# A change to a kernel

A Trainium2 kernel in Tile for eight cores. Each change is traced through the code before it is run; then its result is given, and at the end why.

## The inputs

From the reference program:

~~~python
kernel_name = 'mk_macaron_d1_jaxref_r8_a850a0'
_drawn_inputs = setup_float32
def setup_float32(seed: int=0):
    np.random.seed(seed)
    _w = jnp.asarray
    def _L0_attn_setup():
        import jax, jax.numpy as jnp
        import numpy as np
        D_MODEL = 128
        NUM_HEADS = 16
        HEAD_DIM = D_MODEL // NUM_HEADS
        ALPHA = 1.0
        key = jax.random.key(0)
        ks = jax.random.split(key, 9)
        B, T, D = (2, 256, D_MODEL)
        s = 1.0 / np.sqrt(D)
        inp = {'x': jax.random.normal(ks[0], (B, T, D), dtype=jnp.float32), 'Wq': jax.random.uniform(ks[1], (D, D), jnp.float32, -s, s), 'bq': jax.random.uniform(ks[2], (D,), jnp.float32, -s, s), 'Wk': jax.random.uniform(ks[3], (D, D), jnp.float32, -s, s), 'bk': jax.random.uniform(ks[4], (D,), jnp.float32, -s, s), 'Wv': jax.random.uniform(ks[5], (D, D), jnp.float32, -s, s), 'bv': jax.random.uniform(ks[6], (D,), jnp.float32, -s, s), 'Wo': jax.random.uniform(ks[7], (D, D), jnp.float32, -s, s), 'bo': jax.random.uniform(ks[8], (D,), jnp.float32, -s, s)}
        return inp
    _L0_attn_in = _L0_attn_setup()
    def _L0_ffn_setup():
        import jax, jax.numpy as jnp
        import numpy as np
        B, T, D, E, K = (2, 256, 128, 8, 2)
        H = 2 * D
        key = jax.random.key(0)
        ks = jax.random.split(key, 5)
        s = 0.02
        return {'x': jax.random.normal(ks[0], (B, T, D), jnp.float32), 'Wr': jax.random.normal(ks[1], (D, E), jnp.float32) * s, 'br': jnp.zeros((E,), jnp.float32), 'W1': jax.random.normal(ks[2], (E, D, H), jnp.float32) * s, 'b1': jnp.zeros((E, H), jnp.float32), 'W2': jax.random.normal(ks[3], (E, H, D), jnp.float32) * s, 'b2': jnp.zeros((E, D), jnp.float32)}
    _L0_ffn_in = _L0_ffn_setup()
    _d = {'L0_attn_x': _L0_attn_in['x'], 'L0_attn_Wq': _L0_attn_in['Wq'], 'L0_attn_bq': _L0_attn_in['bq'], 'L0_attn_Wk': _L0_attn_in['Wk'], 'L0_attn_bk': _L0_attn_in['bk'], 'L0_attn_Wv': _L0_attn_in['Wv'], 'L0_attn_bv': _L0_attn_in['bv'], 'L0_attn_Wo': _L0_attn_in['Wo'], 'L0_attn_bo': _L0_attn_in['bo'], 'L0_ffn_Wr': _L0_ffn_in['Wr'], 'L0_ffn_br': _L0_ffn_in['br'], 'L0_ffn_W1': _L0_ffn_in['W1'], 'L0_ffn_b1': _L0_ffn_in['b1'], 'L0_ffn_W2': _L0_ffn_in['W2'], 'L0_ffn_b2': _L0_ffn_in['b2']}
    _x0 = _d['L0_attn_x']
    _d['L0_attn_x'] = jax.random.normal(jax.random.fold_in(jax.random.key(0), 1), (32, 256, 128), dtype=_x0.dtype)
    del _x0
    return _d
def setup_float32(seed=0):
    import zlib
    import numpy as np
    out = dict(_drawn_inputs(seed))
    spreads = {'L0_ffn_br': (0.0, 0.1), 'L0_ffn_b1': (0.0, 0.555), 'L0_ffn_b2': (0.0, 0.1)}
    factors = {'L0_attn_bq': 8.0, 'L0_attn_bk': 8.0}
    for name, (base, spread) in spreads.items():
        noise = np.random.default_rng([zlib.crc32(name.encode()), seed]).standard_normal(out[name].shape)
        drawn = base * np.exp(spread * noise) if base else spread * noise
        out[name] = jnp.asarray(drawn.astype(out[name].dtype))
    for name, factor in factors.items():
        out[name] = (out[name] * factor).astype(out[name].dtype)
    return out
def setup_inputs():
    return {k: jnp.asarray(v).astype(jnp.bfloat16) for k, v in setup_float32(0).items()}
~~~

## The kernel

This version passes the check below.

~~~python
import numpy as np
import ml_dtypes
import concourse.bass as bass
from concourse import mybir
F32 = mybir.dt.float32
BF = mybir.dt.bfloat16
ACTF = mybir.ActivationFunctionType
ALU = mybir.AluOpType
NB = 4
E = 8
H = 16
PAD = 2.0 ** 127
GROUPS = [list(range(8))]
ACT_EXPERTS = (4, 5, 6, 7)
DVE_EXPERTS = (0, 1, 2, 3)
BY_PE = ((1, 0), (1, 1), (2, 2), (2, 3))
def input_shard_spec():
    return {"L0_attn_x": (("core_a", "core_b", "hbm"), None, None)}
def _consts():
    i = np.arange(256)
    q = np.zeros((32, 256), np.float32)
    k = np.zeros((32, 256), np.float32)
    q[16], k[16] = -i, 1.0
    q[17], k[17] = 1.0, i
    for r, blk in enumerate([1, 2, 3, 4, 5, 6, 7, 9, 10, 11, 12, 13, 14, 15]):
        q[18 + r] = np.where(i // 16 < blk, -30000.0, 0.0)
        k[18 + r] = np.where(i // 16 == blk, 1.0, 0.0)
    ident = np.eye(128, dtype=np.float32)
    return np.concatenate([ident, np.tile(q, (4, 1)), np.tile(k, (4, 1))], axis=1).astype(ml_dtypes.bfloat16)
def _expert_rows():
    return np.repeat(np.eye(E, dtype=np.float32), 128, axis=1).astype(ml_dtypes.bfloat16)
class Bank:
    def __init__(self, tc):
        self.tc = tc
        self.first = None
    def mm(self, out, lhsT, rhs):
        nc = self.tc.nc
        first = self.first is None
        ins = nc.tensor.matmul(out, lhsT, rhs, start=first, stop=True, skip_group_check=True)
        if first:
            self.first = ins
        else:
            self.tc.add_manual_dep(
                ins.ins, self.first.ins.name,
                mybir.DependencyInfo(mybir.DependencyClass.NoSync, mybir.DependencyReason.DATA),
                reason="bank clear first")
        return ins
def run(*gens):
    live = [[0.0, k, g, w] for k, (g, w) in enumerate(gens)]
    while live:
        live.sort(key=lambda r: (r[0], r[1]))
        r = live[0]
        try:
            next(r[2])
            r[0] += r[3]
        except StopIteration:
            live.remove(r)
def kernel(tc, ins, outs):
    nc = tc.nc
    out = outs[0]
    x_in = ins["L0_attn_x"]
    ET = mybir.EngineType
    import contextlib
    with contextlib.ExitStack() as st:
        cpool = st.enter_context(tc.sbuf_pool(name="const", bufs=1))
        wpool = st.enter_context(tc.sbuf_pool(name="work", bufs=2))
        ps = st.enter_context(tc.psum_pool(name="ps", bufs=1))
        tags = {}
        def small(shape, dt, name):
            tags[name] = tags.get(name, 0) + 1
            return wpool.tile(shape, dt, name=name, tag=f"{name}_{tags[name]}", bufs=1)
        def ring(shape, dt, name, bufs):
            return wpool.tile(shape, dt, name=name, tag=name, bufs=bufs)
        def bank(shape, dt, name, tag):
            return ps.tile(shape, dt, name=name, tag=tag, bufs={"a": 1, "w": 2, "S": 4, "acc": 1}[tag])
        xb = cpool.tile([128, NB, 2, 128], BF, name="xb")
        xv = x_in.rearrange("b (p t) d -> p b t d", t=2)
        cst_d = nc.inline_tensor(_consts(), name="csts")
        cst = cpool.tile([128, 640], BF, name="cst")
        ident = cst[:, 0:128]
        posq = cst[:, 128:384]
        posk = cst[:, 384:640]
        erow_d = nc.inline_tensor(_expert_rows(), name="erows")
        erow = cpool.tile([E, E * 128], BF, name="erow")
        Wr = ins["L0_ffn_Wr"]
        wr_raw = cpool.tile([128, E], BF, name="wr_raw")
        wr_b = cpool.tile([128, E], BF, name="wr_b")
        wrf = cpool.tile([128, E], F32, name="wrf")
        wr_hi = cpool.tile([128, E], BF, name="wr_hi")
        wr_lo = cpool.tile([128, E], BF, name="wr_lo")
        W1 = ins["L0_ffn_W1"]
        w1_raw = cpool.tile([128, E, 256], BF, name="w1_raw")
        w1_b = cpool.tile([128, E, 256], BF, name="w1_b")
        w1 = cpool.tile([128, E, 256], BF, name="w1")
        w2 = cpool.tile([128, E, 2, 128], BF, name="w2")
        b2 = cpool.tile([E, 128], BF, name="b2")
        wn = cpool.tile([128, 4, 128], BF, name="wn")
        bn = cpool.tile([128, 3], BF, name="bn")
        bo = cpool.tile([1, 128], BF, name="bo")
        blk = st.enter_context(tc.block(name="body", schedule_with_timeline_sim=True))
        nc.sync.dma_start(out=xb[:], in_=xv)
        nc.scalar.dma_start(out=cst[:, 0:128], in_=cst_d[:, 0:128])
        nc.gpsimd.dma_start(out=wr_b[0:127], in_=Wr[127:128, :].partition_broadcast(127))
        nc.scalar.dma_start(out=wr_raw[0:127], in_=Wr[0:127, :])
        nc.sync.dma_start(out=w1_raw[0:127], in_=W1[:, 0:127, :].rearrange("e d h -> d e h"))
        nc.gpsimd.dma_start(out=wr_hi[127:128], in_=ins["L0_ffn_br"][None, :])
        nc.scalar.dma_start(out=w1_b[0:127], in_=W1[:, 127, :].partition_broadcast(127))
        nc.sync.dma_start(out=erow[:], in_=erow_d[:, :])
        nc.sync.dma_start(out=w1[127:128], in_=ins["L0_ffn_b1"][None, :, :])
        for k, nm in enumerate("qkvo"):
            (nc.gpsimd if k < 2 else nc.sync).dma_start(out=wn[:, k], in_=ins["L0_attn_W" + nm][:, :])
        for k, nm in enumerate("qkv"):
            nc.sync.dma_start(out=bn[:, k:k + 1], in_=ins["L0_attn_b" + nm][:, None])
        nc.sync.dma_start(out=w2[:], in_=ins["L0_ffn_W2"].rearrange("e (k p) d -> p e k d", p=128))
        nc.sync.dma_start(out=b2[:], in_=ins["L0_ffn_b2"][:, :])
        nc.sync.dma_start(out=bo[:], in_=ins["L0_attn_bo"][None, :])
        nc.sync.dma_start(out=cst[:, 128:640], in_=cst_d[:, 128:640])
        ones1 = cpool.tile([1, 128], BF, name="ones1")
        eps = cpool.tile([128, 1], F32, name="eps")
        nc.vector.memset(eps[:], 1e-5)
        nc.vector.memset(ones1[:], 1.0)
        nc.vector.memset(wr_lo[:], 0.0)
        nc.scalar.preload_act_table_set("natural_log_exp_and_others")
        xh_all = cpool.tile([128, 12, 2, 128], BF, name="xh_all")
        nc.vector.memset(xh_all[:, :, :, 127:128], 1.0)
        lg_all = cpool.tile([128, 16, 14], F32, name="lg_all")
        nc.vector.memset(lg_all[:], PAD)
        v_all = cpool.tile([128, NB, 2, H, 9], BF, name="v_all")
        wq = cpool.tile([128, 4, 128], BF, name="wq")
        wk = cpool.tile([128, 2, 128], BF, name="wk")
        wv = cpool.tile([128, 128], BF, name="wv")
        wo = cpool.tile([128, 128], BF, name="wo")
        nc.gpsimd.memset(wq[:], 0.0)
        nc.gpsimd.memset(wk[:], 0.0)
        for b in range(NB):
            nc.gpsimd.memset(v_all[:, b, :, :, 8:9], 1.0)
        routed = {}
        cnt = {"xh": 0, "m": 0}
        def router_weights():
            nc.vector.tensor_tensor(wrf[0:127], wr_raw[0:127], wr_b[0:127], ALU.subtract)
            nc.vector.tensor_copy(wr_hi[0:127], wrf[0:127])
            nc.vector.tensor_tensor(wr_lo[0:127], wrf[0:127], wr_hi[0:127], ALU.subtract)
        def attn_weights():
            weff = cpool.tile([128, 3, 128], BF, name="weff")
            c127 = cpool.tile([128, 3], F32, name="c127")
            nc.vector.tensor_copy(c127[:], wn[:, 0:3, 127])
            for k in range(3):
                nc.gpsimd.tensor_scalar(weff[:, k, 0:127], wn[:, k, 0:127], c127[:, k:k + 1], None, ALU.subtract)
            nc.vector.tensor_copy(weff[:, :, 127], bn[:])
            yield
            pt = bank([128, 4, 128], BF, "pt_w", "S")
            for k in range(3):
                nc.tensor.transpose(pt[:, k], weff[:, k], ident)
            nc.tensor.transpose(pt[:, 3], wn[:, 3], ident)
            src = pt.rearrange("p k (g m d) -> p k g m d", g=4, m=4)
            wq5 = wq.rearrange("p v (g m d) -> p v g m d", g=4, m=4)
            wk5 = wk.rearrange("p v (g m d) -> p v g m d", g=4, m=4)
            for mp in range(4):
                nc.vector.tensor_copy(wq5[:, mp, :, mp % 2], src[:, 0, :, mp])
            for s in range(2):
                nc.vector.tensor_copy(wk5[:, s, :, 0:2], src[:, 1, :, 2 * s:2 * s + 2])
            nc.scalar.copy(wv[:], pt[:, 2])
            nc.scalar.copy(wo[:], pt[:, 3])
            yield
        def layernorm(x, nm, nb=1, fast=False, tag="a"):
            stt = small([128, nb, 2, 6], F32, f"bnst{nb}")
            mv = small([128, nb, 2, 2], F32, f"mv{nb}")
            for b in range(nb):
                for t in range(2):
                    nc.vector.bn_stats(stt[:, b, t], x[:, b, t])
                for t in range(2):
                    nc.vector.bn_aggr(mv[:, b, t], stt[:, b, t])
            rs = small([128, nb, 2], F32, f"rs{nb}")
            nc.scalar.activation(rs[:], mv[:, :, :, 1], ACTF.Ln, bias=eps[:], scale=1.0)
            nc.scalar.activation(rs[:], rs[:], ACTF.Exp, scale=-0.5)
            nm_ = small([128, nb, 1], F32, f"nmr{nb}")
            nc.vector.scalar_tensor_tensor(nm_[:], mv[:, :, 0, 0:1], -1.0, rs[:, :, 0:1], ALU.mult, ALU.mult)
            xTs = []
            for b in range(nb):
                xh = xh_all[:, cnt["xh"]]
                cnt["xh"] += 1
                if nm == "a" or fast:
                    nc.scalar.activation(xh[:, 0, 0:127], x[:, b, 0, 0:127], ACTF.Identity, bias=nm_[:, b], scale=rs[:, b, 0:1])
                else:
                    nc.gpsimd.tensor_scalar(xh[:, 0, 0:127], x[:, b, 0, 0:127], rs[:, b, 0:1], nm_[:, b], ALU.mult, ALU.add)
                (nc.gpsimd if nb > 1 and not fast else nc.vector).tensor_scalar(xh[:, 1, 0:127], x[:, b, 1, 0:127], mv[:, b, 1, 0:1], rs[:, b, 1:2], ALU.subtract, ALU.mult)
                pt = bank([128, 2, 128], BF, "pt_x", tag)
                for t in (1, 0):
                    nc.tensor.transpose(pt[:, t], xh[:, t], ident)
                xT = small([128, 256], BF, "xT")
                if fast and b:
                    nc.scalar.copy(xT[:], pt.rearrange("p t d -> p (t d)"))
                elif nm == "a":
                    nc.vector.tensor_copy(xT.rearrange("p (d t) -> p t d", t=2), pt[:])
                else:
                    nc.vector.tensor_copy(xT[:], pt.rearrange("p t d -> p (t d)"))
                xTs.append(xT)
            return xTs
        def router(xTs, tag):
            nb = len(xTs)
            n = 2 * nb
            lp = bank([128, n, E], F32, "lp", tag)
            bk = Bank(tc)
            for b, xT in enumerate(xTs):
                for t in range(2):
                    bk.mm(lp[:, 2 * b + t], xT[:, bass.ts(t, 128)], wr_hi[:])
                    bk.mm(lp[:, 2 * b + t], xT[:, bass.ts(t, 128)], wr_lo[:])
            lg = lg_all[:, 2 * cnt["m"]:2 * cnt["m"] + n]
            cnt["m"] += nb
            nc.vector.tensor_copy(lg[:, :, 0:E], lp[:])
            m8 = small([128, n, 8], F32, f"m8{nb}")
            rep = small([128, n, 14], F32, f"rep{nb}")
            for t in range(n):
                nc.vector.max(m8[:, t], lg[:, t, 0:E])
            d = small([128, n, E], F32, f"dl{nb}")
            nc.vector.tensor_tensor(d[:], lg[:, :, 0:E], m8[:, :, 0:1].to_broadcast([128, n, E]), ALU.subtract)
            ex = small([128, n, E], F32, f"ex{nb}")
            nc.scalar.activation(ex[:], d[:], ACTF.Exp)
            nc.vector.memset(m8[:, :, 2:8], PAD)
            for t in range(n):
                nc.vector.match_replace(rep[:, t], m8[:, t], lg[:, t], -PAD)
            em = small([128, n, E], F32, f"em{nb}")
            nc.vector.scalar_tensor_tensor(em[:], rep[:, :, 0:E], -PAD, ex[:], ALU.is_equal, ALU.mult)
            sm = small([128, n], F32, f"sm{nb}")
            nc.vector.reduce_sum(sm[:], em[:], axis=mybir.AxisListType.X)
            rc = small([128, n], F32, f"rc{nb}")
            nc.vector.reciprocal(rc[:], sm[:])
            gt = small([128, n, E], BF, f"gt{nb}")
            nc.vector.scalar_tensor_tensor(gt[:], em[:], 0.5, rc[:].unsqueeze(2).to_broadcast([128, n, E]), ALU.mult, ALU.mult)
            gp = bank([E, n, 128], BF, "gp", tag)
            for t in range(n):
                nc.tensor.transpose(gp[:, t], gt[:, t], ident)
            gT = small([E, n * 128], BF, f"gT{nb}")
            if nb > 1 and tag == "S":
                nc.scalar.copy(gT[:], gp.rearrange("e t p -> e (t p)"))
            else:
                nc.vector.tensor_copy(gT[:], gp.rearrange("e t p -> e (t p)"))
            return gT
        def spread_dma(gT, nb):
            gd = nc.dram_tensor(f"gd{cnt['m']}", [E, 256 * nb], BF)
            nc.sync.dma_start(out=gd[:, :], in_=gT[:])
            Gs = []
            for b in range(nb):
                G = small([128, E, 256], BF, "G")
                nc.sync.dma_start(out=G[:], in_=gd[:, bass.ts(b, 256)].partition_broadcast(128))
                Gs.append(G)
            return Gs
        def route(keys, x, fast=False, tag="a"):
            nb = len(keys)
            xTs = layernorm(x, "f", nb, fast, tag)
            yield
            if fast:
                router_weights()
            gT = router(xTs, tag)
            Gs = [None] * nb if keys[0] in BY_PE else spread_dma(gT, nb)
            for b, key in enumerate(keys):
                routed[key] = (xTs[b], gT[:, bass.ts(b, 256)], Gs[b])
            yield
        n_act = len(ACT_EXPERTS)
        e0 = ACT_EXPERTS[0]
        def ffn(key, x, xo):
            xT, gT, G = routed.pop(key)
            gx = small([128, n_act, 256], BF, "gx")
            if G is None:
                G = small([128, 4, 256], BF, "Gpe")
                for e in (0, 4, 2, 6):
                    gp = bank([128, 2, 256], F32, "gb", "w")
                    for k in range(2):
                        nc.tensor.matmul(gp[:, k], erow[:, bass.ts(e + k, 128)], gT, start=True, stop=True)
                    if e < 4:
                        nc.scalar.copy(G[:, e:e + 2], gp[:])
                    else:
                        nc.vector.tensor_tensor(gx[:, e - e0:e - e0 + 2], gp[:], xT[:].unsqueeze(1).to_broadcast([128, 2, 256]), ALU.mult)
            else:
                nc.vector.tensor_tensor(gx[:, 0:2], G[:, e0:e0 + 2], xT[:].unsqueeze(1).to_broadcast([128, 2, 256]), ALU.mult)
                for k in range(2, n_act):
                    nc.gpsimd.tensor_tensor(gx[:, k], G[:, e0 + k], xT[:], ALU.mult)
            yield
            acc = bank([128, 2, 128], F32, "acc", "acc")
            bk = Bank(tc)
            for t in range(2):
                bk.mm(acc[:, t], gT[:, bass.ts(t, 128)], b2[:])
            order = (0, 4, 1, 5, 2, 6, 3, 7)
            pend = []
            def second(e, hd):
                for k in range(2):
                    for t in range(2):
                        bk.mm(acc[:, t], hd[:, k, bass.ts(t, 128)], w2[:, e, k])
            for e in order:
                hp = bank([128, 2, 256], F32, "hp", "w")
                on_act = e in ACT_EXPERTS
                rhs = gx[:, e - e0] if on_act else xT[:]
                for k in range(2):
                    nc.tensor.matmul(hp[:, k], w1[:, e, bass.ts(k, 128)], rhs, start=True, stop=True)
                hd = ring([128, 2, 256], BF, "hd", 10)
                if on_act:
                    nc.scalar.activation(hd[:], hp[:], ACTF.Relu)
                else:
                    nc.vector.scalar_tensor_tensor(hd[:], hp[:], 0.0, G[:, e].unsqueeze(1).to_broadcast([128, 2, 256]), ALU.max, ALU.mult)
                pend.append((e, hd))
                if len(pend) > 2:
                    second(*pend.pop(0))
                yield
            for p in pend:
                second(*p)
            nc.vector.tensor_tensor(xo, acc[:], x, ALU.add)
            yield
        qkv = {}
        def attn_pre(b, x):
            (xT,) = layernorm(x, "a", tag="S")
            yield
            q = small([128, 4, 256], BF, "q")
            kk = small([128, 2, 256], BF, "kk")
            for s in range(2):
                qp = bank([128, 2, 256], F32, "qp", "S")
                for k in range(2):
                    nc.tensor.matmul(qp[:, k], wq[:, 2 * s + k], xT[:], start=True, stop=True)
                nc.vector.scalar_tensor_tensor(q[:, 2 * s:2 * s + 2], qp[:], 0.35355339059327373, posq.unsqueeze(1).to_broadcast([128, 2, 256]), ALU.mult, ALU.add)
                yield
                if s == 0:
                    kp = bank([128, 2, 256], F32, "kp", "S")
                    for k in range(2):
                        nc.tensor.matmul(kp[:, k], wk[:, k], xT[:], start=True, stop=True)
                    nc.vector.tensor_tensor(kk[:], kp[:], posk.unsqueeze(1).to_broadcast([128, 2, 256]), ALU.add)
                    yield
            vp = bank([128, 2, 128], F32, "vp", "S")
            va = v_all[:, b]
            for t in range(2):
                nc.tensor.matmul(vp[:, t], xT[:, bass.ts(t, 128)], wv[:], start=True, stop=True)
            nc.scalar.copy(va[:, :, :, 0:8], vp.rearrange("p t (h d) -> p t h d", d=8))
            qkv[b] = (q, kk, va)
            yield
        pvs = {}
        def attn_sm(b):
            q, kk, va = qkv[b]
            p0s = {}
            p1s = {}
            for s in range(2):
                for g2 in (0, 2):
                    sps = [bank([128, 2, 256], F32, "sp", "S") for _ in range(2)]
                    for m in range(2):
                        for k, sp in enumerate(sps):
                            gs = slice(32 * (g2 + k), 32 * (g2 + k) + 32)
                            nc.tensor.matmul(sp[:, m], kk[gs, s, 0:128], q[gs, 2 * s + m], start=True, stop=True)
                    for k, sp in enumerate(sps):
                        p0 = ring([128, 2, 256], BF, "p0", 16)
                        nc.scalar.activation(p0[:], sp[:], ACTF.Exp)
                        nc.gpsimd.affine_select(p0[:, :, 0:128], p0[:, :, 0:128], [[0, 2], [1, 128]], ALU.is_ge, 0.0, base=0, channel_multiplier=-1)
                        p0s[(s, g2 + k)] = p0
                        yield
            for g2 in (0, 2):
                sps = [bank([128, 4, 128], F32, "sp1", "S") for _ in range(2)]
                for mp in range(4):
                    for k, sp in enumerate(sps):
                        gs = slice(32 * (g2 + k), 32 * (g2 + k) + 32)
                        nc.tensor.matmul(sp[:, mp], kk[gs, mp // 2, 128:256], q[gs, mp, 128:256], start=True, stop=True)
                for k, sp in enumerate(sps):
                    p1 = ring([128, 4, 128], BF, "p1", 8)
                    nc.scalar.activation(p1[:], sp[:], ACTF.Exp)
                    nc.gpsimd.affine_select(p1[:], p1[:], [[0, 4], [1, 128]], ALU.is_ge, 0.0, base=0, channel_multiplier=-1)
                    p1s[g2 + k] = p1
                    yield
            qkv[b] = (p0s, p1s, va)
        def attn_pv(b, tag):
            p0s, p1s, va = qkv.pop(b)
            pv = bank([128, 2, H, 9], F32, "pv", tag)
            pvs[b] = pv
            bk = Bank(tc)
            for s in range(2):
                for g in range(4):
                    for m in range(2):
                        h = 4 * g + 2 * s + m
                        for t in range(2):
                            bk.mm(pv[:, t, h], p0s[(s, g)][:, m, bass.ts(t, 128)], va[:, 0, h])
            for g in range(4):
                for mp in range(4):
                    h = 4 * g + mp
                    bk.mm(pv[:, 1, h], p1s[g][:, mp], va[:, 1, h])
            yield
        def attn_post(b, x, xo, tag):
            pv = pvs.pop(b)
            rc = small([128, 2, H], F32, "rcd")
            nc.vector.reciprocal(rc[:], pv[:, :, :, 8])
            o = small([128, 2, 128], BF, "o")
            for t in range(2):
                nc.vector.tensor_tensor(o[:, t].rearrange("p (h d) -> p h d", d=8), pv[:, t, :, 0:8], rc[:, t].unsqueeze(2).to_broadcast([128, H, 8]), ALU.mult)
            yield
            op = bank([128, 2, 128], BF, "op", tag)
            for t in range(2):
                nc.tensor.transpose(op[:, t], o[:, t], ident)
            oT = small([128, 256], BF, "oT")
            nc.vector.tensor_copy(oT.rearrange("p (t d) -> p t d", t=2), op.rearrange("p b (d t) -> p t b d", t=2))
            yp = bank([128, 2, 128], F32, "yp", tag)
            bk2 = Bank(tc)
            for t in range(2):
                bk2.mm(yp[:, t], oT[:, bass.ts(t, 128)], wo[:])
                bk2.mm(yp[:, t], ones1[:], bo[:])
            nc.vector.tensor_tensor(xo, yp[:], x, ALU.add)
            yield
        x1 = cpool.tile([128, NB, 2, 128], F32, name="x1")
        x2 = cpool.tile([128, NB, 2, 128], F32, name="x2")
        x3 = [cpool.tile([128, 256], BF, name=f"x3_{b}") for b in range(NB)]
        every = [cpool.tile([128, 8, 256], BF, name=f"ev{b}") for b in range(NB)]
        ov = out.rearrange("(r b) (p t) d -> b p r (t d)", r=8, t=2)
        def R1(b):
            return route([(1, k) for k in b], xb[:, b[0]:b[-1] + 1], fast=b[0] == 0, tag="S" if b[0] else "a")
        def R2(b, tag):
            return route([(2, b)], x2[:, b:b + 1], tag=tag)
        def M1(b):
            return ffn((1, b), xb[:, b], x1[:, b])
        def pre(b):
            return attn_pre(b, x1[:, b:b + 1])
        def sm(b):
            return attn_sm(b)
        def post(b):
            tag = "S" if b == NB - 1 else "a"
            yield from attn_pv(b, tag)
            yield from attn_post(b, x1[:, b], x2[:, b], tag)
            yield from R2(b, tag)
        def step(g, n=-1):
            while n:
                if next(g, g) is g:
                    return
                n -= 1
        def seq(*gens):
            for g in gens:
                yield from g
        with tc.collective(replica_groups=GROUPS, shared_outs=[e[:] for e in every], sems=4) as cc:
            def M2(b):
                yield from ffn((2, b), x2[:, b], x3[b].rearrange("p (t d) -> p t d", t=2))
                cc.remote_dma_broadcast_einops(every[b][:], x3[b][:], remote_sem=cc.sems[b], repeat="R p f -> S p R f")
                yield
            def store(b):
                cc.wait_inc(cc.sems[b], 16, acquire=[every[b][:]])
                n = 2 if b == NB - 1 else 1
                for k in range(n):
                    sl = slice(8 // n * k, 8 // n * (k + 1))
                    (nc.scalar if k else nc.sync).dma_start(out=ov[b, :, sl], in_=every[b][:, sl])
            run((R1([0, 1]), 1))
            r23 = R1([2, 3])
            step(r23, 1)
            for k in range(4):
                sl = slice(2 * k, 2 * k + 2)
                (nc.gpsimd if k > 1 else nc.vector).tensor_tensor(w1[0:127, sl], w1_raw[0:127, sl], w1_b[0:127, sl], ALU.subtract)
            run((attn_weights(), 1))
            junk = bank([128, 2, 256], F32, "junk", "w")
            for k in range(40):
                nc.tensor.matmul(junk[:, k % 2], ident, xb[:, 0], start=True, stop=True)
            run((M1(0), 1))
            step(r23)
            run((pre(0), 1))
            def slot(b, fill):
                s, p = sm(b), (pre(b + 1) if b + 1 < NB else iter(()))
                if b:
                    step(s, 4)
                    step(p, 1)
                    step(s, 4)
                    step(p)
                    step(s)
                else:
                    step(s)
                    run((fill.pop(0), 1))
                    step(p)
                run((post(b), 1))
                for f in fill:
                    run((f, 1))
            slot(0, [M1(1), M1(2)])
            slot(1, [M1(3)])
            slot(2, [M2(0)])
            slot(3, [M2(1)])
            store(0)
            run((M2(2), 1))
            store(1)
            run((M2(3), 1))
            store(2)
            store(3)
~~~

## The check

Each version is built for the chip and then run in the instruction-level simulator with its race detector on. The run must end, and the outputs must be finite and agree with the reference within bounds. A version can fail by a data race, a semaphore race, a deadlock, NaN or inf, wrong values, a read of memory that it has not written, or a refusal by the build. The simulator fills memory that was never written with NaN and refuses most reads of bytes that still belong to an earlier tile. Tile gives a tile its slot at its first write; tiles of one tag take their slots in the order in which the code first writes them, while other ready work may be reordered; a deadlock over slots is found when the kernel is built.

## Change 1, to the kernel above

~~~diff
--- before.py
+++ after.py
@@ -10,6 +10,7 @@
 E = 8
 H = 16
 PAD = 2.0 ** 127
+S_MAX = 70.0
 GROUPS = [list(range(8))]
 ACT_EXPERTS = (4, 5, 6, 7)
 DVE_EXPERTS = (0, 1, 2, 3)
@@ -26,7 +27,10 @@
         q[18 + r] = np.where(i // 16 < blk, -30000.0, 0.0)
         k[18 + r] = np.where(i // 16 == blk, 1.0, 0.0)
     ident = np.eye(128, dtype=np.float32)
-    return np.concatenate([ident, np.tile(q, (4, 1)), np.tile(k, (4, 1))], axis=1).astype(ml_dtypes.bfloat16)
+    head = np.arange(128) // 8
+    same = (head[:, None] == head[None, :]).astype(np.float32)
+    mine = (head[:, None] == np.arange(H)[None, :]).astype(np.float32)
+    return np.concatenate([ident, same, mine, np.tile(q, (4, 1)), np.tile(k, (4, 1))], axis=1).astype(ml_dtypes.bfloat16)
 def _expert_rows():
     return np.repeat(np.eye(E, dtype=np.float32), 128, axis=1).astype(ml_dtypes.bfloat16)
 class Bank:
@@ -66,20 +70,28 @@
         wpool = st.enter_context(tc.sbuf_pool(name="work", bufs=2))
         ps = st.enter_context(tc.psum_pool(name="ps", bufs=1))
         tags = {}
+        spool = st.enter_context(tc.sbuf_pool(name="slow", bufs=1))
+        slow = []
         def small(shape, dt, name):
+            if slow:
+                return spool.tile(shape, dt, name="s_" + name, tag="s_" + name, bufs=1)
             tags[name] = tags.get(name, 0) + 1
             return wpool.tile(shape, dt, name=name, tag=f"{name}_{tags[name]}", bufs=1)
         def ring(shape, dt, name, bufs):
+            if slow:
+                return spool.tile(shape, dt, name="s_" + name, tag="s_" + name, bufs=3)
             return wpool.tile(shape, dt, name=name, tag=name, bufs=bufs)
         def bank(shape, dt, name, tag):
             return ps.tile(shape, dt, name=name, tag=tag, bufs={"a": 1, "w": 2, "S": 4, "acc": 1}[tag])
         xb = cpool.tile([128, NB, 2, 128], BF, name="xb")
         xv = x_in.rearrange("b (p t) d -> p b t d", t=2)
         cst_d = nc.inline_tensor(_consts(), name="csts")
-        cst = cpool.tile([128, 640], BF, name="cst")
+        cst = cpool.tile([128, 784], BF, name="cst")
         ident = cst[:, 0:128]
-        posq = cst[:, 128:384]
-        posk = cst[:, 384:640]
+        same = cst[:, 128:256]
+        mine = cst[:, 256:272]
+        posq = cst[:, 272:528]
+        posk = cst[:, 528:784]
         erow_d = nc.inline_tensor(_expert_rows(), name="erows")
         erow = cpool.tile([E, E * 128], BF, name="erow")
         Wr = ins["L0_ffn_Wr"]
@@ -99,7 +111,7 @@
         bo = cpool.tile([1, 128], BF, name="bo")
         blk = st.enter_context(tc.block(name="body", schedule_with_timeline_sim=True))
         nc.sync.dma_start(out=xb[:], in_=xv)
-        nc.scalar.dma_start(out=cst[:, 0:128], in_=cst_d[:, 0:128])
+        nc.scalar.dma_start(out=cst[:, 0:272], in_=cst_d[:, 0:272])
         nc.gpsimd.dma_start(out=wr_b[0:127], in_=Wr[127:128, :].partition_broadcast(127))
         nc.scalar.dma_start(out=wr_raw[0:127], in_=Wr[0:127, :])
         nc.sync.dma_start(out=w1_raw[0:127], in_=W1[:, 0:127, :].rearrange("e d h -> d e h"))
@@ -114,8 +126,13 @@
         nc.sync.dma_start(out=w2[:], in_=ins["L0_ffn_W2"].rearrange("e (k p) d -> p e k d", p=128))
         nc.sync.dma_start(out=b2[:], in_=ins["L0_ffn_b2"][:, :])
         nc.sync.dma_start(out=bo[:], in_=ins["L0_attn_bo"][None, :])
-        nc.sync.dma_start(out=cst[:, 128:640], in_=cst_d[:, 128:640])
+        nc.sync.dma_start(out=cst[:, 272:784], in_=cst_d[:, 272:784])
+        brow = cpool.tile([1, 2, 128], BF, name="brow")
+        for k, nm in enumerate("qk"):
+            nc.gpsimd.dma_start(out=brow[:, k], in_=ins["L0_attn_b" + nm][None, :])
         ones1 = cpool.tile([1, 128], BF, name="ones1")
+        ones = cpool.tile([128, 128], BF, name="ones")
+        nc.vector.memset(ones[:], 1.0)
         eps = cpool.tile([128, 1], F32, name="eps")
         nc.vector.memset(eps[:], 1e-5)
         nc.vector.memset(ones1[:], 1.0)
@@ -126,23 +143,56 @@
         lg_all = cpool.tile([128, 16, 14], F32, name="lg_all")
         nc.vector.memset(lg_all[:], PAD)
         v_all = cpool.tile([128, NB, 2, H, 9], BF, name="v_all")
-        wq = cpool.tile([128, 4, 128], BF, name="wq")
-        wk = cpool.tile([128, 2, 128], BF, name="wk")
-        wv = cpool.tile([128, 128], BF, name="wv")
-        wo = cpool.tile([128, 128], BF, name="wo")
-        nc.gpsimd.memset(wq[:], 0.0)
-        nc.gpsimd.memset(wk[:], 0.0)
+        def attn_weight_tiles(pool, nm):
+            W = [pool.tile([128, 4, 128], BF, name="wq" + nm), pool.tile([128, 2, 128], BF, name="wk" + nm),
+                 pool.tile([128, 128], BF, name="wv" + nm), pool.tile([128, 128], BF, name="wo" + nm),
+                 pool.tile([1, 128], BF, name="bo" + nm)]
+            nc.gpsimd.memset(W[0][:], 0.0)
+            nc.gpsimd.memset(W[1][:], 0.0)
+            return W
+        W_fast = attn_weight_tiles(cpool, "")
         for b in range(NB):
             nc.gpsimd.memset(v_all[:, b, :, :, 8:9], 1.0)
         routed = {}
-        cnt = {"xh": 0, "m": 0}
+        cnt = {"xh": 0, "m": 0, "gd": 0}
         def router_weights():
             nc.vector.tensor_tensor(wrf[0:127], wr_raw[0:127], wr_b[0:127], ALU.subtract)
             nc.vector.tensor_copy(wr_hi[0:127], wrf[0:127])
             nc.vector.tensor_tensor(wr_lo[0:127], wrf[0:127], wr_hi[0:127], ALU.subtract)
-        def attn_weights():
-            weff = cpool.tile([128, 3, 128], BF, name="weff")
-            c127 = cpool.tile([128, 3], F32, name="c127")
+        def guard():
+            pt = bank([128, 2, 128], BF, "pt_g", "S")
+            for k in range(2):
+                nc.tensor.transpose(pt[:, k], wn[:, k], ident)
+            wT = small([128, 2, 128], BF, "wT")
+            nc.scalar.copy(wT[:], pt[:])
+            brs = small([1, 2, 128], BF, "brs")
+            nc.gpsimd.tensor_scalar(brs[:], brow[:], 0.125, None, ALU.mult)
+            gg = bank([128, 2, 128], F32, "gg", "S")
+            bk = Bank(tc)
+            for k in range(2):
+                bk.mm(gg[:, k], wT[:, k], wT[:, k])
+                bk.mm(gg[:, k], brow[:, k], brs[:, k])
+            gk = small([128, 128], F32, "gk")
+            nc.vector.tensor_tensor(gk[:], gg[:, 1], same, ALU.mult)
+            pr = small([128, 128], F32, "pr")
+            rsum = small([128, 1], F32, "rsum")
+            nc.vector.scalar_tensor_tensor(pr[:], gg[:, 0], 1.0, gk[:], ALU.mult, ALU.mult, accum_out=rsum[:])
+            rb = small([128, H], BF, "rb")
+            nc.vector.tensor_scalar(rb[:], mine, rsum[:], None, ALU.mult)
+            fp = bank([128, H], F32, "fp", "S")
+            nc.tensor.matmul(fp[:], ones[:], rb[:], start=True, stop=True)
+            mx = small([128, 1], F32, "mx")
+            nc.vector.reduce_max(mx[:], fp[:], axis=mybir.AxisListType.X)
+            limit = S_MAX ** 2 * 8 / (136.0 ** 2 * 1.04)
+            safe = small([128, 1], F32, "safe")
+            nc.vector.tensor_scalar(safe[:], mx[:], limit, None, ALU.is_le)
+            flag = small([1, 1], mybir.dt.int32, "flag")
+            nc.vector.tensor_scalar(flag[:], mx[0:1], limit, None, ALU.is_gt)
+            return safe, flag
+        def attn_weights(W, scale):
+            wq, wk, wv, wo, bo_ = W
+            weff = small([128, 3, 128], BF, "weff")
+            c127 = small([128, 3], F32, "c127")
             nc.vector.tensor_copy(c127[:], wn[:, 0:3, 127])
             for k in range(3):
                 nc.gpsimd.tensor_scalar(weff[:, k, 0:127], wn[:, k, 0:127], c127[:, k:k + 1], None, ALU.subtract)
@@ -155,12 +205,14 @@
             src = pt.rearrange("p k (g m d) -> p k g m d", g=4, m=4)
             wq5 = wq.rearrange("p v (g m d) -> p v g m d", g=4, m=4)
             wk5 = wk.rearrange("p v (g m d) -> p v g m d", g=4, m=4)
+            one = 1.0 if scale is None else scale[:]
             for mp in range(4):
-                nc.vector.tensor_copy(wq5[:, mp, :, mp % 2], src[:, 0, :, mp])
+                nc.vector.tensor_scalar(wq5[:, mp, :, mp % 2], src[:, 0, :, mp], one, None, ALU.mult)
             for s in range(2):
                 nc.vector.tensor_copy(wk5[:, s, :, 0:2], src[:, 1, :, 2 * s:2 * s + 2])
             nc.scalar.copy(wv[:], pt[:, 2])
-            nc.scalar.copy(wo[:], pt[:, 3])
+            nc.scalar.activation(wo[:], pt[:, 3], ACTF.Copy, scale=one)
+            nc.gpsimd.tensor_scalar(bo_[:], bo[:], 1.0 if scale is None else scale[0:1], None, ALU.mult)
             yield
         def layernorm(x, nm, nb=1, fast=False, tag="a"):
             stt = small([128, nb, 2, 6], F32, f"bnst{nb}")
@@ -177,8 +229,12 @@
             nc.vector.scalar_tensor_tensor(nm_[:], mv[:, :, 0, 0:1], -1.0, rs[:, :, 0:1], ALU.mult, ALU.mult)
             xTs = []
             for b in range(nb):
-                xh = xh_all[:, cnt["xh"]]
-                cnt["xh"] += 1
+                if slow:
+                    xh = small([128, 2, 128], BF, "xh")
+                    nc.gpsimd.memset(xh[:, :, 127:128], 1.0)
+                else:
+                    xh = xh_all[:, cnt["xh"]]
+                    cnt["xh"] += 1
                 if nm == "a" or fast:
                     nc.scalar.activation(xh[:, 0, 0:127], x[:, b, 0, 0:127], ACTF.Identity, bias=nm_[:, b], scale=rs[:, b, 0:1])
                 else:
@@ -205,8 +261,12 @@
                 for t in range(2):
                     bk.mm(lp[:, 2 * b + t], xT[:, bass.ts(t, 128)], wr_hi[:])
                     bk.mm(lp[:, 2 * b + t], xT[:, bass.ts(t, 128)], wr_lo[:])
-            lg = lg_all[:, 2 * cnt["m"]:2 * cnt["m"] + n]
-            cnt["m"] += nb
+            if slow:
+                lg = small([128, n, 14], F32, "lg")
+                nc.vector.memset(lg[:], PAD)
+            else:
+                lg = lg_all[:, 2 * cnt["m"]:2 * cnt["m"] + n]
+                cnt["m"] += nb
             nc.vector.tensor_copy(lg[:, :, 0:E], lp[:])
             m8 = small([128, n, 8], F32, f"m8{nb}")
             rep = small([128, n, 14], F32, f"rep{nb}")
@@ -237,7 +297,8 @@
                 nc.vector.tensor_copy(gT[:], gp.rearrange("e t p -> e (t p)"))
             return gT
         def spread_dma(gT, nb):
-            gd = nc.dram_tensor(f"gd{cnt['m']}", [E, 256 * nb], BF)
+            cnt["gd"] += 1
+            gd = nc.dram_tensor(f"gd{cnt['gd']}", [E, 256 * nb], BF)
             nc.sync.dma_start(out=gd[:, :], in_=gT[:])
             Gs = []
             for b in range(nb):
@@ -252,13 +313,13 @@
             if fast:
                 router_weights()
             gT = router(xTs, tag)
-            Gs = [None] * nb if keys[0] in BY_PE else spread_dma(gT, nb)
+            Gs = [None] * nb if keys[0] in BY_PE and not slow else spread_dma(gT, nb)
             for b, key in enumerate(keys):
                 routed[key] = (xTs[b], gT[:, bass.ts(b, 256)], Gs[b])
             yield
         n_act = len(ACT_EXPERTS)
         e0 = ACT_EXPERTS[0]
-        def ffn(key, x, xo):
+        def ffn(key, x, xo, scale=None):
             xT, gT, G = routed.pop(key)
             gx = small([128, n_act, 256], BF, "gx")
             if G is None:
@@ -303,10 +364,11 @@
                 yield
             for p in pend:
                 second(*p)
-            nc.vector.tensor_tensor(xo, acc[:], x, ALU.add)
+            nc.vector.scalar_tensor_tensor(xo, acc[:], 1.0 if scale is None else scale[:], x, ALU.mult, ALU.add)
             yield
         qkv = {}
-        def attn_pre(b, x):
+        def attn_pre(b, x, W):
+            wq, wk, wv = W[:3]
             (xT,) = layernorm(x, "a", tag="S")
             yield
             q = small([128, 4, 256], BF, "q")
@@ -324,7 +386,7 @@
                     nc.vector.tensor_tensor(kk[:], kp[:], posk.unsqueeze(1).to_broadcast([128, 2, 256]), ALU.add)
                     yield
             vp = bank([128, 2, 128], F32, "vp", "S")
-            va = v_all[:, b]
+            va = vs[:] if slow else v_all[:, b]
             for t in range(2):
                 nc.tensor.matmul(vp[:, t], xT[:, bass.ts(t, 128)], wv[:], start=True, stop=True)
             nc.scalar.copy(va[:, :, :, 0:8], vp.rearrange("p t (h d) -> p t h d", d=8))
@@ -377,7 +439,8 @@
                     h = 4 * g + mp
                     bk.mm(pv[:, 1, h], p1s[g][:, mp], va[:, 1, h])
             yield
-        def attn_post(b, x, xo, tag):
+        def attn_post(b, x, xo, tag, W):
+            wo, bo_ = W[3:]
             pv = pvs.pop(b)
             rc = small([128, 2, H], F32, "rcd")
             nc.vector.reciprocal(rc[:], pv[:, :, :, 8])
@@ -394,9 +457,53 @@
             bk2 = Bank(tc)
             for t in range(2):
                 bk2.mm(yp[:, t], oT[:, bass.ts(t, 128)], wo[:])
-                bk2.mm(yp[:, t], ones1[:], bo[:])
+                bk2.mm(yp[:, t], ones1[:], bo_[:])
             nc.vector.tensor_tensor(xo, yp[:], x, ALU.add)
             yield
+        def attn_sm_max(b):
+            q, kk, va = qkv[b]
+            p0s = {(s, g): small([128, 2, 256], BF, f"p0_{s}{g}") for s in range(2) for g in range(4)}
+            p1s = {g: small([128, 4, 128], BF, f"p1_{g}") for g in range(4)}
+            for h in range(H):
+                g, mp = divmod(h, 4)
+                gs = slice(32 * g, 32 * g + 32)
+                for i in range(2):
+                    sp = bank([128, 256], F32, "sx", "S")
+                    nc.tensor.matmul(sp[:], q[gs, mp, bass.ts(i, 128)], kk[gs, mp // 2], start=True, stop=True)
+                    ss = small([128, 256], F32, "ss")
+                    nc.vector.tensor_copy(ss[:], sp[:])
+                    nc.gpsimd.affine_select(ss[:], ss[:], [[-1, 256]], ALU.is_ge, -3.0e38, base=128 * i, channel_multiplier=1)
+                    mx = small([128, 1], F32, "mxs")
+                    nc.vector.reduce_max(mx[:], ss[:], axis=mybir.AxisListType.X)
+                    nc.vector.tensor_scalar(ss[:], ss[:], mx[:], -1.0e30, ALU.subtract, ALU.max)
+                    pm = small([128, 256], BF, "pm")
+                    nc.scalar.activation(pm[:], ss[:], ACTF.Exp)
+                    tp = bank([128, 2, 128], BF, "tp", "S")
+                    for j in range(i + 1):
+                        nc.tensor.transpose(tp[:, j], pm[:, bass.ts(j, 128)], ident)
+                    nc.vector.tensor_copy(p0s[(mp // 2, g)][:, mp % 2, bass.ts(i, 128)], tp[:, 0])
+                    if i:
+                        nc.vector.tensor_copy(p1s[g][:, mp], tp[:, 1])
+            qkv[b] = (p0s, p1s, va)
+        def slow_path():
+            slow.append(1)
+            nonlocal vs
+            vs = spool.tile([128, 2, H, 9], BF, name="s_v")
+            nc.gpsimd.memset(vs[:, :, :, 8:9], 1.0)
+            W = attn_weight_tiles(spool, "_s")
+            run((attn_weights(W, None), 1))
+            for b in range(NB):
+                x1s = small([128, 1, 2, 128], F32, "x1s")
+                x2s = small([128, 2, 128], F32, "x2s")
+                run((route([(0, b)], xb[:, b:b + 1]), 1))
+                run((ffn((0, b), xb[:, b], x1s[:, 0]), 1))
+                run((attn_pre(b, x1s[:], W), 1))
+                attn_sm_max(b)
+                run((attn_pv(b, "a"), 1))
+                run((attn_post(b, x1s[:, 0], x2s[:], "a", W), 1))
+                nc.vector.tensor_copy(xb[:, b], x2s[:])
+            slow.pop()
+        vs = None
         x1 = cpool.tile([128, NB, 2, 128], F32, name="x1")
         x2 = cpool.tile([128, NB, 2, 128], F32, name="x2")
         x3 = [cpool.tile([128, 256], BF, name=f"x3_{b}") for b in range(NB)]
@@ -407,15 +514,15 @@
         def R2(b, tag):
             return route([(2, b)], x2[:, b:b + 1], tag=tag)
         def M1(b):
-            return ffn((1, b), xb[:, b], x1[:, b])
+            return ffn((1, b), xb[:, b], x1[:, b], safe)
         def pre(b):
-            return attn_pre(b, x1[:, b:b + 1])
+            return attn_pre(b, x1[:, b:b + 1], W_fast)
         def sm(b):
             return attn_sm(b)
         def post(b):
             tag = "S" if b == NB - 1 else "a"
             yield from attn_pv(b, tag)
-            yield from attn_post(b, x1[:, b], x2[:, b], tag)
+            yield from attn_post(b, x1[:, b], x2[:, b], tag, W_fast)
             yield from R2(b, tag)
         def step(g, n=-1):
             while n:
@@ -437,12 +544,16 @@
                     sl = slice(8 // n * k, 8 // n * (k + 1))
                     (nc.scalar if k else nc.sync).dma_start(out=ov[b, :, sl], in_=every[b][:, sl])
             run((R1([0, 1]), 1))
+            safe, flag = guard()
             r23 = R1([2, 3])
             step(r23, 1)
             for k in range(4):
                 sl = slice(2 * k, 2 * k + 2)
                 (nc.gpsimd if k > 1 else nc.vector).tensor_tensor(w1[0:127, sl], w1_raw[0:127, sl], w1_b[0:127, sl], ALU.subtract)
-            run((attn_weights(), 1))
+            run((attn_weights(W_fast, safe), 1))
+            unsafe = nc.values_load(flag[0:1, 0:1], min_val=0, max_val=1)
+            with tc.If(unsafe > 0, preferred_fallthrough_block=False, name="unsafe"):
+                slow_path()
             junk = bank([128, 2, 256], F32, "junk", "w")
             for k in range(40):
                 nc.tensor.matmul(junk[:, k % 2], ident, xb[:, 0], start=True, stop=True)
~~~

### Trace

1. The diff in order:
 - `S_MAX` is added, and `_consts` gains `same` [128,128] and `mine` [128,16]; `cst` grows 640 to 784 columns and its two DMAs split at 272.
 - `spool` (bufs=1) is added, with a `slow` list that switches `small` and `ring` to `s_` tags.
 - `brow` (two gpsimd DMAs) and `ones` are added.
 - Attention weights move into `attn_weight_tiles`, which adds a scaled output bias.
 - `guard()` yields `safe` and `flag`, using three "S" banks.
 - `attn_weights` takes a scale; `weff` and `c127` become `small` tiles.
 - `layernorm`, `router`, `route`, `attn_pre`, `attn_post` and `ffn` get slow branches, weight arguments or a scale argument; `spread_dma` names its DRAM tensor by `cnt["gd"]`.
 - `attn_sm_max` and `slow_path` are added under `tc.If(unsafe > 0)`.

2. Constants. 128+128+16+256+256 = 784. `posq = cst[:, 272:528]` and `posk = cst[:, 528:784]` are filled by the DMA of 272:784; `ident`, `same` and `mine` by the DMA of 0:272. No column is left unwritten.

3. Guard orientation. `wn` is [out, in]. `transpose(pt[:, k], wn[:, k])` gives wT[in, out], so `bk.mm(gg[:, k], wT[:, k], wT[:, k])` is the Gram matrix over outputs. The bias part is a K=1 matmul of [1,128] by [1,128], written over the same columns. `gg` is 1024 bytes, one bank. Are the accumulate bits right? `Bank` sets start only on the first matmul and orders the rest behind it. In the Trainium skill's PSUM page that start clears the whole bank's bits over the written quadrants, so the first write to `gg[:, 1]` overwrites and its second adds. Sound.

4. Guard operands. `gk` reads `gg[:, 1]` from PSUM and `same` from SBUF: one PSUM input. `pr` reads `gg[:, 0]` and `gk`: again one. `brs` on gpsimd touches SBUF only. `rb` is bf16 with an fp32 pointer scalar. `ones` and `rb` are both bf16 for the matmul, and `fp` is [128,16] F32. All are written before they are read.

5. Which way does the flag go? limit = 4900*8/(18496*1.04) = 39200/19235.8 = 2.04. Wq entries are uniform within ±0.0884, variance 1/384, so a Gram diagonal is about 128/384 = 0.333. Biases are scaled by 8 to ±0.707; b²/8 averages 0.021. A head's sum is about 8*0.354² = 1.0, and the 56 off-diagonal products are of order 0.001 each with mixed signs. The maximum over 16 heads should be near 1.2, below 2.04. So `safe` = 1.0 and `flag` = 0: the branch is built but not executed.

6. Fast values. `one` becomes the pointer `safe[:]`; multiplying bf16 weights by 1.0 and rounding back is exact. `wo` and `bo_` likewise. In `ffn`, acc*1.0 + x equals the old add; `M2` passes no scale. Is `safe` bound before `M1` uses it? `safe, flag = guard()` precedes `run((M1(0), 1))`. The ScalarE `Copy` with a [128,1] scale is the form the skill allows for ACTIVATE operands; `bo_` uses `scale[0:1]`, on the same partition as `bo`.

7. SBUF space, since the slow pool adds much. Bytes per partition, small tiles rounded up to 32:
 - const: xb 2048, cst 1568, erow 2048, router weights 160, w1 trio 12288, w2 4096, b2 256, wn 1024, bn 32, bo 256, brow 512, ones1, ones and eps 544, xh_all 6144, lg_all 896, v_all 2304, W_fast 2304, x1 and x2 8192, x3 2048, every 16384 = 63104.
 - work: layernorm statistics 1664, xT 12*512 = 6144, router 3776+3968, G 4*4096 = 16384, gx 8*2048 = 16384, Gpe 4*2048 = 8192, hd 10240, q 8192, kk 4096, p0 16384, p1 8192, rcd 512, o and oT 4096, guard 2208, weff and c127 800 = 111232.
 - slow: weights 2304, s_v 576, weff and c127 800, x1s and x2s 2048, layernorm with xh and xT 1184, lg and router 1120, G 4096, gx 2048, hd 3072, q and kk 3072, p0 8*1024, p1 4*1024, ss, mxs and pm 1568, rcd, o and oT 1152 = 35328.
 The sum is 209664. The SBUF page gives about 208 KiB usable. It fits with about 3,200 to spare; any reservation made by the collective is not printed.

8. Does the slow branch deadlock at build? The build schedules it although the chip skips it.
 - `hd` has 3 slots: after the third append `second` is issued for the first, so the fourth write waits on matmuls already written.
 - `s_xT` of `route` is last read in `ffn`, before `attn_pre` writes the next one. `s_G`, `s_gx` and `s_gT1` also end within `ffn`.
 - `ss`, `mxs` and `pm` have one slot; each pass finishes its reads before the next pass's first write in code order.
 - p0 and p1 have 12 distinct tags, read by `attn_pv` before the next b.
 - Bank "a": `pt_x`, `lp`, `gp`, then `pv`, `op`, `yp` in turn; `pv` is last read by `o`, before `op` is written.
 - "S" holds `sx` and `tp` of four. At the If, `pt_x` of `r23` and `pt_w` have all their readers traced.
 No cycle.

9. Names in the slow branch. `nonlocal vs` binds to `vs = None` in `kernel`, set before the call. Default tags follow names, and `wq_s` differs from `wq`. `gd` names use `cnt["gd"]`, so they stay unique. `xh_all` still uses 12 entries, as slow mode takes its own. `slow.pop()` restores fast mode before `junk`.

10. Slow operands. `sx` matmul: lhsT [32,128], rhs [32,256], output 1 KiB; start partition 32g on both operands. `affine_select` on gpsimd works on `ss` in SBUF after a vector copy out of PSUM. `tp[:, 1]` is read only when i=1, when it is written. Pool reads no PSUM anywhere.

11. Ordering at the branch. `xb` is read by the earlier layernorms and `junk`, and written by `tensor_copy(xb[:, b], x2s[:])` inside the If. Could a later `M1` overtake it? Tile tracks read and write dependencies and schedules an If as a discrete unit. `values_load(flag[0:1, 0:1])` reads a tile written by VectorE; how that load is tracked is not in the printed lines. The collective begins its broadcasts only in `M2`, after the If, and its waits are unaltered.

12. Weighing. No certain fault appears. The tightest places are the about 3 KiB of free SBUF and the runtime If inside a scheduled block and a collective. The riskiest new access is the register load of `flag`, closed by `nc.vector.tensor_scalar(flag[:], mx[0:1], limit, None, ALU.is_gt)` under Tile's tracking. The forecast is a pass; if it fails, a build refusal over space is likeliest.

Verdict before the run: it passes the check (chance of passing: 72 in 100).

### Result

The version deadlocked.

~~~text
concourse.bass_interp.DeadlockException: Deadlock detected!
Tile bo_163 (needed by I-335, InstTensorScalarPtr from kernel.py::215) is waiting for a slot of tag 'bo' (without tag= or offset=, a tile's tag is its name) of pool 'const' (bufs=1); all of that tag's slots are held by bo_121.
Tile p0_4691 (needed by I-4692, InstActivation from kernel.py::409) is waiting for a slot of tag 'p0' (without tag= or offset=, a tile's tag is its name) of pool 'work' (bufs=16); all of that tag's slots are held by p0_4069, p0_4072, p0_4081, p0_4084, p0_4111, p0_4114, p0_4123, p0_4126, p0_4381, p0_4384, p0_4393, p0_4396, p0_4423, p0_4426, p0_4435, p0_4438.
Tile sp_4709 (needed by I-4711, InstMatmult from kernel.py::406) is waiting for a slot of tag 'S' of pool 'ps' (bufs=4); all of that tag's slots are held by sp_4685, sp_4686, sp_4697, sp_4698.
If the tiles on a line above must be live at the same time, raise bufs= for their tag or give some of them another tag.
Core 0, ins I-3928, InstMatmult from kernel.py::43 deadlocked waiting for instruction I-335, InstTensorScalarPtr from kernel.py::215 to complete in instruction I-3928
Core 0, ins I-3929, InstMatmult from kernel.py::43 deadlocked waiting for instruction I-3928, InstMatmult from kernel.py::43 to start in instruction I-3929
Core 0, ins I-3930, InstMatmult from kernel.py::43 deadlocked waiting for instruction I-335, InstTensorScalarPtr from kernel.py::215 to complete in instruction I-3930
Core 0, ins I-3930, InstMatmult from kernel.py::43 deadlocked waiting for instruction I-3929, InstMatmult from kernel.py::43 to start in instruction I-3930
Core 0, ins I-3931, InstTensorTensor from kernel.py::461 deadlocked waiting for instruction I-3928, InstMatmult from kernel.py::43 to complete in instruction I-3931
Core 0, ins I-3931, InstTensorTensor from kernel.py::461 deadlocked waiting for instruction I-3930, InstMatmult from kernel.py::43 to complete in instruction I-3931
[cut]
~~~

## Trying a fix

The first tile line names the root: `bo_163`, first written by I-335, wants the slot of tag 'bo' in pool 'const' (bufs=1), held by `bo_121`. The change set this off with `name="bo" + nm`: for `W_fast` `nm` is empty, so the scaled bias takes the name, hence the tag, of the raw output bias. I-335, `nc.gpsimd.tensor_scalar(bo_[:], bo[:], ...)`, reads `bo_121` while it writes `bo_163`, and the slow path's weights read `bo_121` again. I-3928 and I-3930 are the bias matmuls of `attn_post`; they wait for I-335, and the `p0` and `sp` waits are likely consequences. The message is cut. Raw and scaled bias must be live together, so they need separate slots: different tags, or a larger `bufs` for the tag. A distinct name does that for both pools; `wq`, `wk`, `wv` and `wo` clash with no other name printed.

~~~diff
--- before.py
+++ after.py
@@ -147,5 +147,5 @@
             W = [pool.tile([128, 4, 128], BF, name="wq" + nm), pool.tile([128, 2, 128], BF, name="wk" + nm),
                  pool.tile([128, 128], BF, name="wv" + nm), pool.tile([128, 128], BF, name="wo" + nm),
-                 pool.tile([1, 128], BF, name="bo" + nm)]
+                 pool.tile([1, 128], BF, name="bo_scaled" + nm)]
             nc.gpsimd.memset(W[0][:], 0.0)
             nc.gpsimd.memset(W[1][:], 0.0)
~~~

The scaled bias gets its own slot in each pool, so I-335 can write while `bo_121` stays readable, and the bias matmuls can start. The new const slot costs 256 bytes per partition; step 7 already counted it in 209664, leaving about 3,200 of the about 212,800. The `p0` and `sp` rings are otherwise as in the passing kernel. A second fault around the register load of `flag` or the runtime If may have been hidden; a pass is likelier. Chance of passing: 79 in 100.

The patched version passed the check.

The run confirms the separate tag: every tile found a slot, and the values passed. By step 5's estimate `flag` is 0, so it likely says nothing of the values that `slow_path` computes. The patch cures the fault for the check, adds no order and gives up no part of the change; its cost is one slot in the const pool. In the slow pool the scaled bias already had a slot of its own, under the name `bo_s`, so there the patch changes only the name. The code shows no other name to mend. The patched version was not run on a chip.

## Why change 1 failed

The rule comes from the message and the code: a tile without `tag=` or `offset=` takes its name as tag, and a slot is freed only after all accesses of the tile that holds it. An instruction that reads the holder while it first-writes the next tile of a one-slot tag therefore waits for its own completion. Before the change `bo` was the only tile of that name, and `bk2.mm(yp[:, t], ones1[:], bo[:])` read it directly.

On a chip. The build stops while the instructions are being ordered, so no program exists and nothing reaches a chip.

The trace in hindsight. Step 9 failed. It looked at default tags, noted that they "follow names, and `wq_s` differs from `wq`", and stopped at the suffix of the slow pool. Expanding all five names with `nm=""` gives wq, wk, wv, wo and bo, and `name="bo"` already stood in `cpool`. Both lines and `bufs=1` were printed.

Step 7 shows the same slip: it counts `bo` 256 and again a `bo` inside W_fast's 2304, two slots where the tag gave one. The patched version does have both, so the total matches that version.

Step 6 is right about the values and operands of `bo_`, but did not ask about slots. Step 8 looked for slot cycles only in the slow branch and the banks held at the If; its "No cycle" answers only that question, and step 12's "No certain fault appears" took it for the whole kernel. Step 12 also pointed at the wrong places, SBUF space and the load of `flag`: the patched version, which holds both biases and keeps that load, was built and passed.

To carry over. When a change builds tiles through a helper with `name="..." + suffix`, expand every name for each suffix in use, the empty one included, and compare it with the names already in that pool. With `bufs=1`, an instruction that reads the old tile and first-writes the new one under the same tag can never be placed. The same holds where any other access of the old tile has to come after the first write of the new one.
